# A change to a kernel

A Trainium2 kernel in raw Bass. Each change is traced through the code before it is run; then its result is given, and at the end why.

## The inputs

From the reference program:

~~~python
kernel_name = 'mk_flamingo_gated_d2_seqx_r8_c0b0f7'
~~~

The reference program's inputs, by name, type and shape:

~~~text
x: float32 [64, 64, 256]
ctx_512: float32 [64, 64, 64]
g_xattn: float32 [2]
g_ffn: float32 [2]
L0_ffn_gate_w: float32 [64, 256]
L0_ffn_gu_w: float32 [64, 128, 256]
L0_ffn_dp_w: float32 [64, 256, 64]
L0_ffn_sh_gate_w: float32 [64, 256]
L0_ffn_sh_up_w: float32 [64, 256]
L0_ffn_sh_down_w: float32 [256, 64]
L0_ffn_sh_gate1_w: float32 [1, 256]
L1_xattn_Wc: float32 [256, 256]
L1_xattn_bc: float32 [256]
L1_ffn_w_fc: float32 [1024, 256]
L1_ffn_w_proj: float32 [256, 1024]
~~~

## The kernel

This version passes the check below. Parts that the changes do not touch are left out, as marked.

~~~python
import numpy as np
import concourse.bass as bass
from concourse import mybir
ALU = mybir.AluOpType
ACT = mybir.ActivationFunctionType
AX = mybir.AxisListType
F32 = mybir.dt.float32
F16 = mybir.dt.float16
BF16 = mybir.dt.bfloat16
I32 = mybir.dt.int32
RMAX = bass.bass_isa.ReduceOp.max
P = 128
B, S, H = 64, 64, 256
C = 64
NT = B * S // P
G = 4
E, I = 64, 64
NPAIR = E // 2
CH = 512
NCH = B * S // CH
TPC = CH // P
KT = H // P
FF = 1024
NF = FF // P
# ... lines 25 to 50 left out
FLOOR = 1.5 * 2.0 ** 14
# ... lines 52 to 56 left out
FGRP = 4
NX = 4
# ... lines 59 to 145 left out
def chunks(eng, body):
    body(0, False, True)
    with eng.Fori(1, NCH - 1) as c:
        body(c, True, True)
    body(NCH - 1, True, False)
# ... lines 151 to 158 left out
def flamingo_block(nc, x_in, ctx, ctxT, gates, consts, wpairs, wsmall, wshdown, wc_in, bc_in, wfc_in, wproj_in, out):
    sb = lambda name, shape, dt=F32: nc.alloc_sbuf_tensor(name, shape, dt)
# ... lines 161 to 174 left out
    AM, HM, FS = sb("AM", [P, NT]), sb("HM", [P, NCH * NF // FGRP]), sb("FS", [P, 24])
# ... lines 176 to 233 left out
    row_mr = [a.rearrange("p (t c) -> p t c", c=2) for a in (HM[:, 0:8], HM[:, 8:16], FS[:, 2:10], FS[:, 10:18])]
# ... lines 235 to 257 left out
    cnt = FS[:, 0:NHALF]
# ... lines 259 to 288 left out
    R, HS = ([carve([CH]) for _ in range(4)] for _ in range(2))
    U8 = [carve([NF, CH], BF16) for _ in range(2)]
    assert used[0] <= 4 * 4 * CH
    used[0] = 4 * 4 * CH
    YO = [carve([2 * H]) for _ in range(2)]
    CX = [arena[:, n * 2 * CH:(n + 1) * 2 * CH] for n in range(NX)]
    UX = [arena[:, n * 2 * CH:(n + 1) * 2 * CH] for n in range(NX, 2 * NX)]
# ... lines 296 to 304 left out
    X8 = hb[:, 0:KT * NT * P].rearrange("p (k n) -> p k n", k=KT)
# ... lines 306 to 347 left out
    A = [{n: sem(f"{n}{layer}") for n in names if layer or n not in later} for layer in range(2)]
# ... lines 349 to 383 left out
    fnames = ("one", "tp_ready", "xf_ready", "am_done", "amx", "ams", "abs_ready", "c_done", "sx_ready", "u_done", "x8_ready",
              "wam", "was", "wabs", "wc_done", "wu_done", "w8_ready", "hm_done",
              "hr", "fs", "h_ready", "r_ready", "hs_ready", "hc_done", "hu_done", "y_ready", "y_done")
    F = {n: sem("f_" + n) for n in fnames}
    with nc.Block() as block:
# ... lines 389 to 396 left out
        def _(sp):
# ... lines 398 to 496 left out
            with sp.Fori(0, NCH) as c:
# ... lines 498 to 501 left out
            for i in range(2):
                sp.wait_ge(stored[i], 16 * NCH)
        @block.gpsimd
        def _(pool):
# ... lines 506 to 515 left out
            def rstd(slots, mean_var, shifted, dst, l, n, count):
                pool.tensor_tensor(shifted[:, slots, :], mean_var[:, slots, 1:2], epsilon[:, :].unsqueeze(1).to_broadcast([P, count, 1]), ALU.add).then_inc(l["ve"], 1)
                pool.wait_ge(l["ve"], n)
                pool.tensor_tensor(dst[:, slots, :], shifted[:, slots, :], neghalf[:, :].unsqueeze(1).to_broadcast([P, count, 1]), ALU.pow).then_inc(l["rs"], count)
            def attention(layer, a):
# ... lines 521 to 527 left out
                    pool.memset(one_row, 1.0).then_inc(F["one"], 1)
                for j in range(2):
                    pool.memset(VD[j].rearrange("p b w -> p (b w)"), 0.0).then_inc(a["vd_set"], 1)
                pool.wait_ge(a["vd_set"], 2)
                for j in range(2):
                    for b in range(2):
                        pool.tensor_copy(VD[j][:, b, 0:npair * w].rearrange("p (n w) -> p n w", w=w)[:, :, C:w],
                                         ones.rearrange("p (n k) -> p n k", k=nk)).then_inc(a["vd_set"], 1)
                def step(t, j):
                    if layer == 1:
                        post, pre = inside(t - 2), inside(t + 4)
                        if post:
                            pool.wait_ge(LND["mv"], STAT_BASE[3] + t - 1)
                        if pre:
                            pool.wait_ge(LNA["mv"], STAT_BASE[2] + t + 5)
                        slots = slice(j, 3 + j, 2) if post and pre else slice(2 + j, 3 + j) if post else slice(j, j + 1)
                        if post or pre:
                            rstd(slots, mv, ve, rs, LND, t + 5, post + pre)
                    if layer == 0 and inside(t, 0, HT):
                        for n in (2 * t, 2 * t + 1):
                            pool.wait_ge(whi_done, 2 * n + 2)
                            pool.tensor_tensor(gu_view(n, SW), stage[n % 2][0].rearrange("p m e i -> p e m i"), gu_view(n, 0), ALU.subtract).then_inc(wlo_done, 1)
                            pool.wait_ge(wlo_done, 2 * n + 1)
                            stand_alone(pool, side_v)
                            pool.tensor_tensor(RW[I:P, 2 * n:2 * n + 2, KT * P:SW], stage[n % 2][1][I:P],
                                               RW[I:P, 2 * n:2 * n + 2, KT * P:SW], ALU.subtract).then_inc(wlo_done, 1)
                            pool.wait_ge(wlo_done, 2 * n + 2)
                            stand_alone(pool, side_v)
                    if layer == 0 and inside(t + 4, 0, HT):
                        pool.wait_ge(LNA["mv"], t + 5)
                        slot = (t + 4) % 4
                        deviations(*(v[:, slot:slot + 1, :] for v in (mv, ve, rs)), 1)
                if layer == 0:
                    for t in range(-4, HT + 1):
                        step(t, t % 2)
                else:
                    pool.wait_ge(LNA["mv"], STAT_BASE[2] + 1)
                    rstd(slice(0, 1), mv, ve, rs, LND, 1, 1)
                    for t in range(-3, LAST + 1):
                        for n in range(5 * (t + 3), min(5 * (t + 4), 8 * HT)):
                            gather(8 * HT + n)
                        step(t, t % 2)
            def gather(n):
                t, k = n // 8, n % 8
                if n >= NYA:
                    pool.wait_ge(d_ya[n % NYA], 16 * (n // NYA))
                if n >= 16:
                    pool.wait_ge(M["cb"], n - 15)
                pool.indirect_dma_start(MINE[t // HT][t % 2][:, k, :], None, ys[t // HT],
                                        bass.IndirectOffsetOnAxis(ap=idx[:, t, k:k + 1], axis=0)).then_inc(d_ya[n % NYA], 16)
            attention(0, A[0])
            for part in range(NHALF):
                for q in range(NB):
                    pool.wait_ge(LND["mv"], HT * part + QT * (q + 1))
                    pool.wait_ge(LNA["rs"], HT * (2 * part + 1) + QT * q)
                    deviations(row_mr[q], ve, row_mr[q][:, :, 1:2], QT)
                for t in range(HT * part, HT * (part + 1)):
                    b, i = t // QT, t % QT
                    if t == QT:
                        pool.wait_ge(LNA["mv"], NT)
                        deviations(own_mr, ver_own, own_mr[:, :, 1:2], HT)
                    pool.wait_ge(R_["place"], place_at("index", b))
                    for n in range(t * 8, t * 8 + 8):
                        if n >= NSENT:
                            pool.wait_ge(sent[n % NSENT], 16 * (n // NSENT))
                        pool.indirect_dma_start(xs[part], bass.IndirectOffsetOnAxis(ap=at_row[part][:, t % HT, n % 8:n % 8 + 1], axis=0), ROW[b][:, i, :].bitcast(F32), None).then_inc(sent[n % NSENT], 16)
            for i in range(2):
                pool.wait_ge(d_ys[i], 16 * NG // 2)
            for n in range(8 * HT):
                gather(n)
            for i in range(2):
                pool.wait_ge(d_ys[i], 16 * NGG // 2)
# ... lines 600 to 605 stand in the diff
                pool.wait_ge(F["u_done"], c + 1)
                pool.tensor_tensor(X8[:, :, c * CH:(c + 1) * CH], ux.rearrange("p (k t) -> p k t", k=KT),
                                   cx.rearrange("p (k t) -> p k t", k=KT), ALU.subtract).then_inc(F["x8_ready"], 1)
        @block.scalar
        def _(act):
            def weight_magnitudes(n):
                act.wait_ge(F["was"], 4)
                if n >= 2:
                    act.wait_ge(F["w8_ready"], n - 1)
                src = (WF, WP)[n // 2][:, (n % 2) * 2 * CH:(n % 2 + 1) * 2 * CH]
                act.activation(CW8[n % 2], src, ACT.Abs, scale=FS[:, 18 + n // 2:19 + n // 2]).then_inc(F["wabs"], 1)
            act.wait_ge(d_small, 16 * 4)
            act.activation(tg[:, :], gate[:, :], ACT.Tanh).then_inc(tanh_done, 1)
            def high_keys(n):
                b0, b1 = PIECES[n]
                act.wait_ge(d_kt[min(n, 1)], 32)
                act.copy(KH[:, b0:b1, :].rearrange("p b t -> p (b t)"), KF[:, b0 * S:b1 * S]).then_inc(kt_hi, 1)
            high_keys(0)
            def attention(layer, a, part=0):
                nk, d, npair, w, nmx, nsc = attention_shape(layer)
                lo, hi = span(layer, part)
                within = lambda t: inside(t, lo, hi)
                def blocks(v, half):
                    at = v[half * S:(half + 1) * S, 0, half * d:(half + 1) * d]
                    return bass.AP(at.tensor, at.offset, [list(at.ap[0]), [4 * W0, 2], [w + 2 * d, npair], [1, d]])
                act.wait_ge(a["vd_set"], 6)
                if layer == 1:
                    act.wait_ge(d_ctx[0], 32 + 32)
                def exps(t, j, u):
                    n = t * 2 * nsc + u
                    back = 4 // (2 * nsc)
                    if past(t, back):
                        act.wait_ge(a["pv_ready"], t - back + 1)
                    act.wait_ge(a["sc_ready"], n + 1)
                    act.activation(EX[(u + (0 if nsc == 2 else 2 * j)) % 4], bank[4 + u % 2][:, :], ACT.Exp,
                                   scale=d ** -0.5).then_inc(a["ex_ready"], 1)
                def high_weights(n):
                    act.wait_ge(d_stage[n % 2], 48 * (n // 2 + 1))
                    act.copy(gu_view(n, 0), stage[n % 2][0].rearrange("p m e i -> p e m i")).then_inc(whi_done, 1)
                    act.copy(RW[:, 2 * n:2 * n + 2, KT * P:SW], stage[n % 2][1]).then_inc(whi_done, 1)
                def step(t, j):
                    if within(t):
                        for u in range(nsc):
                            exps(t, j, u)
                    if layer == 0 and part == 0 and within(t):
                        high_weights(2 * t)
                    if within(t):
                        for u in range(nsc, 2 * nsc):
                            exps(t, j, u)
                    if layer == 0 and part == 0 and within(t):
                        high_weights(2 * t + 1)
                    if within(t + 2):
                        if past(t, 0):
                            act.wait_ge(a["sc_ready"], (t + 1) * 2 * nsc)
                        act.wait_ge(a["t1_ready"], t + 3)
                        act.copy(Q1[j], bank[0][:, :].rearrange("p (g s) -> p g s", g=G)).then_inc(a["q_hi"], 1)
                    if within(t + 1):
                        act.wait_ge(a["t2_ready"], t + 2)
                        act.copy(Q2[1 - j][0:w], bank[1][0:w, :].rearrange("p (g s) -> p g s", g=G)).then_inc(a["q2_ready"], 1)
                    if layer == 1 and within(t - 1):
                        act.wait_ge(a["ont_ready"], t)
                        act.copy(ONT[1 - j], bank[7][:, 0:H].rearrange("p (k t) -> p k t", k=KT)).then_inc(a["onts_ready"], 1)
                    if within(t):
                        act.wait_ge(a["pv_ready"], t + 1)
                        if past(t, 1):
                            act.wait_ge(a["ot_ready"], t)
                        act.copy(PVS[0:w].rearrange("p g (b s) -> p g b s", b=2),
                                 bank[6][0:w, :].rearrange("p (b g s) -> p g b s", b=2, g=G)).then_inc(a["pvs_ready"], 1)
                    if within(t + 2):
                        if layer == 0 and t in (-2, 2, HT - 2):
                            act.wait_ge(d_ctx[t > 0], 64 if t > 2 else 32)
                        if layer == 1 and known(t) and t == 2:
                            act.wait_ge(d_ctx[1], 64 + 7 * 32)
                        if past(t, 0):
                            act.wait_ge(a["pv_ready"], t + 1)
                        for half in range(2):
                            act.copy(blocks(VD[j], half), V[half * S:(half + 1) * S, bass.ds((t + 2) * 2, 2), :]
                                     .rearrange("p b (n r) -> p b n r", r=2 * d)[:, :, :, half * d:(half + 1) * d]).then_inc(a["vd_ready"], 1)
# ... lines 684 to 698 left out
                    scattered(act, QT * (FRESH[b] + 1))
                act.copy(ROW[b][:, :, 0:H], XN).then_inc(R_["hi"], 1)
            def turned(b):
                for m in range(2):
                    act.wait_ge(R_["tp"], 2 * b + m + 1)
                    if b >= 1 and m == 0:
                        act.wait_ge(R_["lg"], b)
                        act.wait_ge(R_["gu"], b)
                    act.copy(XT[:, :, m * 2 * P:(m + 1) * 2 * P].rearrange("p n (i t) -> p n i t", i=2),
                             tpb[m].rearrange("p i n t -> p n i t")).then_inc(R_["xt"], 1)
            def shared_gate(b):
                act.wait_ge(R_["gu"], b + 1)
                if b >= 1:
                    act.wait_ge(R_["inner"], inner_at("low", b - 1))
                act.activation(INN[0:I], bank[5][0:I, :], ACT.Tanh, scale=0.5).then_inc(R_["sth"], 1)
            def exps_of(b):
                act.wait_ge(R_["top"], top_at("negated", b))
                if b >= 1:
                    act.wait_ge(R_["place"], place_at("weighted", b - 1))
                for i in range(QT):
                    mm = act.activation(EXL[:, i, :], LG[:, i, 0:E], ACT.Exp, bias=nv[:, i, :])
                mm.then_inc(R_["ex"], 1)
                if b >= 2:
                    act.wait_ge(R_["inner"], inner_at("gain", b - 2))
                act.activation(th[b % 2], LG[:, :, E:E + 1], ACT.Tanh, scale=0.5).then_inc(R_["ex"], 1)
            def shared_high(b):
                act.wait_ge(R_["inner"], inner_at("product", b))
                if b >= 1:
                    act.wait_ge(R_["sdn"], b)
                act.copy(SIH[0:I], INN[0:I]).then_inc(R_["sih"], 1)
            for part in range(NHALF):
                first, end = NB * part, NB * (part + 1)
                attention(0, A[0], part)
                act.wait_ge(A[0]["x_done"], HT * (part + 1))
                high(first)
                if part == 0:
                    act.wait_ge(d_route, 16 * 4)
                    act.copy(RW[:, E, 0:KT * P].rearrange("p (k w) -> p k w", k=KT), smf[:, :, E:E + 2 * I]).then_inc(R_["split"], 1)
                    act.copy(RW[:, E, KT * P:SW], shared).then_inc(R_["split"], 1)
                turned(first)
                for s in range(first + 1, end + 1):
                    if s < end:
                        high(s)
                    shared_gate(s - 1)
                    exps_of(s - 1)
                    if s < end:
                        turned(s)
                    shared_high(s - 1)
            def turned_rows(g):
                act.wait_ge(R_["tp"], TURNS + 2 * g + 1)
                if g == 1:
                    act.wait_ge(R_["table"], TABLE_DONE)
                if g >= 2:
                    act.wait_ge(M["gu"], (g - 2) * GT + 2)
                act.copy(XTP[g % 2][:, :, 0:2 * P].rearrange("p n (i t) -> p n i t", i=2), tpb[0].rearrange("p i n t -> p n i t")).then_inc(R_["xt"], 1)
            turned_rows(0)
            for g in range(NGG + 1):
                j = g % 2
                if g + 1 < NGG:
                    turned_rows(g + 1)
                if g < NGG:
                    act.wait_ge(M["gu"], (g + 1) * GT)
                    if g >= 2:
                        act.wait_ge(M["in"], g - 1)
                    act.activation(SL[j], gub[j][0:I, :], ACT.Silu).then_inc(M["sl"], 1)
                    act.wait_ge(M["in"], g + 1)
                    if g >= 2:
                        act.wait_ge(M["dn"], g - 1)
                    act.copy(IH[j][0:I], IN[j].rearrange("p (q t) -> p q t", q=GT)).then_inc(M["ih"], 1)
                if g >= 1:
                    i = g - 1
                    act.wait_ge(M["dn"], i + 1)
                    if i >= 2:
                        act.wait_ge(d_ys[i % 2], 16 * (i // 2))
                    act.copy(YS[i % 2][:, 2:4, :], yb[i % 2][1]).then_inc(M["ya"], 1)
            attention(1, A[1])
            act.wait_ge(F["ams"], 5)
            act.wait_ge(F["xf_ready"], NT)
            for c in range(NCH):
                if c >= NX:
                    act.wait_ge(F["x8_ready"], c - NX + 1)
                part = XF[:, :, c * CH:(c + 1) * CH]
                act.activation(CX[c % NX].rearrange("p (k t) -> p k t", k=KT), part, ACT.Abs, scale=FS[:, 17:18]).then_inc(F["abs_ready"], 1)
                if c >= 1:
                    act.activation(UX[c % NX].rearrange("p (k t) -> p k t", k=KT), part, ACT.Copy, scale=FS[:, 11:12]).then_inc(F["sx_ready"], 1)
            act.wait_ge(F["fs"], 1)
            def squares(c, j):
                def square(f):
                    n = c * NF + f
                    act.wait_ge(F["r_ready"], n + 1)
                    if past(c, 1) or f >= 4:
                        act.wait_ge(F["hu_done"], n - 3)
                    act.activation(HS[f % 4], R[f % 4], ACT.Square).then_inc(F["hs_ready"], 1)
                for f in range(NF):
                    if past(c, 1) or f >= 4:
                        act.wait_ge(F["hs_ready"], c * NF + f - 3)
                    act.wait_ge(F["h_ready"], NCH * NF // FGRP + c * NF + f + 1)
                    act.activation(R[f % 4], bank[f % 4][:, :], ACT.Relu, scale=FS[:, 22:23]).then_inc(F["r_ready"], 1)
                    if f:
                        square(f - 1)
                square(NF - 1)
            tiles(act, NCH, squares)
        @block.vector
        def _(dve):
            def low_keys(n):
                b0, b1 = PIECES[n]
                dve.wait_ge(kt_hi, n + 1)
                dve.tensor_tensor(KL[0:C, b0:b1, :].rearrange("p b t -> p (b t)"), KF[0:C, b0 * S:b1 * S],
                                  KH[0:C, b0:b1, :].rearrange("p b t -> p (b t)"), ALU.subtract).then_inc(kv_ready, 1)
            def stats(t, j, layer):
                n, l = STAT_BASE[layer] + t + 1, LNS[layer]
                dve.bn_stats(st[:, j, :], tile_x(t)).then_inc(l["stats"], 1)
                dve.wait_ge(l["stats"], n)
                stand_alone(dve, side_v)
                dve.bn_aggr(mv[:, j, :], st[:, j, :]).then_inc(l["mv"], 1)
            def norm(j, dst, src, done):
                mean, dev = (mv[:, j, 0:1], rs[:, j, :]) if j >= 0 else (own_mr[:, -1 - j, 0:1], own_mr[:, -1 - j, 1:2])
                for d in dst[:-1]:
                    dve.tensor_scalar(d, src, mean, dev, ALU.subtract, ALU.mult)
                dve.tensor_scalar(dst[-1], src, mean, dev, ALU.subtract, ALU.mult).then_inc(done, 1)
            def rooted(t):
                return min(t + 4, NT) + min(max(t - 2, 0), NT)
            def everywhere(dst, n, turns, done):
                dve.wait_ge(F["amx"], turns)
                dve.tensor_reduce(dst, bank[7][:, 0:n * P].rearrange("p (n t) -> p n t", n=n), AX.X, ALU.max).then_inc(done, 1)
            def biggest(dst, src, done):
                dve.tensor_reduce(dst, src, AX.X, ALU.max, apply_absolute_value=True).then_inc(done, 1)
            def weight_scales(s):
                if s == 0:
                    dve.wait_ge(d_wf, 32)
                    biggest(FS[:, 1:2], WF, F["wam"])
                elif s == 1:
                    biggest(FS[:, 2:3], WP, F["wam"])
                else:
                    everywhere(FS[:, 4:6], 2, 1, F["was"])
                    dve.wait_ge(F["was"], 1)
                    dve.tensor_scalar(FS[:, 9:11], FS[:, 4:6], 1.0 / FP8_MAX, 1e-6, ALU.mult, ALU.max).then_inc(F["was"], 1)
                    dve.wait_ge(F["was"], 2)
                    dve.reciprocal(FS[:, 12:14], FS[:, 9:11]).then_inc(F["was"], 1)
                    dve.wait_ge(F["was"], 3)
                    dve.tensor_scalar(FS[:, 18:20], FS[:, 12:14], GRID, None, ALU.mult).then_inc(F["was"], 1)
            def quantise(src, inv, cc, uu, n, kind):
                dve.wait_ge(F[{"w": "wabs", "": "abs_ready"}[kind]], n + 1)
                dve.tensor_scalar(cc, cc, FLOOR, None, ALU.max).then_inc(F[kind + "c_done"], 1)
                dve.wait_ge(F[kind + "c_done"], n + 1)
                dve.scalar_tensor_tensor(uu, src, inv, cc, ALU.mult, ALU.add).then_inc(F[kind + "u_done"], 1)
            def weight_rounding(n):
                part = slice((n % 2) * 2 * CH, (n % 2 + 1) * 2 * CH)
                src = (WF, WP)[n // 2][:, part]
                dst = (WF8, WP8)[n // 2].rearrange("p k f -> p (k f)")[:, part]
                quantise(src, FS[:, 12 + n // 2:13 + n // 2], CW8[n % 2], UW8[n % 2], n, "w")
                dve.wait_ge(F["wu_done"], n + 1)
                dve.tensor_tensor(dst, UW8[n % 2], CW8[n % 2], ALU.subtract).then_inc(F["w8_ready"], 1)
            def attention(layer, a, part=0):
                nk, d, npair, w, nmx, nsc = attention_shape(layer)
                lo, hi = span(layer, part)
                within = lambda t: inside(t, lo, hi)
                gpu = G // nmx
                ln = 0 if layer == 0 else 2
                if layer == 0 and part == 1:
                    dve.wait_ge(R_["sdn"], NB)
# ... lines 860 to 883 left out
                def later(t, m):
                    if layer == 1 and 0 <= 5 * (t + 1) + m < 8 * HT:
                        add(8 * HT + 5 * (t + 1) + m, 8 * NT)
                def step(t, j):
# ... lines 888 to 933 left out
                    if within(t - 1) and layer == 0:
                        dve.wait_ge(a["on_ready"], t)
                        dve.scalar_tensor_tensor(tile_x(t - 1), ON[1 - j], tg[:, 0:1], tile_x(t - 1), ALU.mult, ALU.add).then_inc(a["x_done"], 1)
                    if within(t + 2):
                        dve.wait_ge(a["q_hi"], t + 3)
                        dve.tensor_tensor(Q1[j][C:P], bank[0][C:P, :].rearrange("p (g s) -> p g s", g=G),
                                          Q1[j][C:P], ALU.subtract).then_inc(a["q_ready"], 1)
# ... lines 941 to 954 left out
                    if within(t - 1) and layer == 1:
                        dve.wait_ge(a["y_ready"], t)
                        dve.scalar_tensor_tensor(tile_x(t - 1), bank[1][:, 0:H], tg[:, 1:2], tile_x(t - 1), ALU.mult, ALU.add).then_inc(a["x_done"], 1)
# ... lines 958 to 981 left out
            def add(n, end):
                if 0 <= n < end:
# ... lines 984 to 987 left out
                    dve.scalar_tensor_tensor(tile_x(t), MINE[t // HT][t % 2][:, k, :], W8[:, t, k:k + 1], tile_x(t), ALU.mult, ALU.add).then_inc(M["cb"], 1)
            def normalise(b):
# ... lines 990 to 993 left out
                for i in range(QT):
                    t = QT * b + i
                    mm = dve.tensor_scalar(XN[:, i, :], tile_x(t), own[:, i, 0:1], own[:, i, 1:2], ALU.subtract, ALU.mult)
                mm.then_inc(LNA["out"], QT)
            def low(b):
                dve.wait_ge(R_["hi"], b + 1)
                dve.tensor_tensor(ROW[b][:, :, H:2 * H], XN, ROW[b][:, :, 0:H], ALU.subtract).then_inc(R_["lo"], 1)
            def shared_inner(b):
                dve.wait_ge(R_["sth"], b + 1)
                dve.scalar_tensor_tensor(INN[0:I], INN[0:I], 1.0, bank[5][0:I, :], ALU.add, ALU.mult).then_inc(R_["inner"], 1)
                dve.wait_ge(R_["inner"], inner_at("gate", b))
                dve.tensor_tensor(INN[0:I], bank[5][I:P, :], INN[0:I], ALU.mult).then_inc(R_["inner"], 1)
            def shared_low(b):
# ... lines 1007 to 1010 left out
                dve.tensor_tensor(SIL[0:I], INN[0:I], SIH[0:I], ALU.subtract).then_inc(R_["inner"], 1)
            def shared_gain(b):
                dve.wait_ge(R_["ex"], 2 * b + 2)
                dve.tensor_scalar(sg[b % 2], th[b % 2], 1.0, quarter, ALU.add, ALU.mult).then_inc(R_["inner"], 1)
            def shared_out(b):
                dve.wait_ge(R_["sdn"], b + 1)
                dve.wait_ge(R_["inner"], inner_at("gain", b))
                for i in range(QT):
                    t = QT * b + i
                    mm = dve.scalar_tensor_tensor(tile_x(t), bank[6 + i // 2][:, i % 2 * H:(i % 2 + 1) * H], sg[b % 2][:, i, :], tile_x(t), ALU.mult, ALU.add)
# ... lines 1021 to 1023 left out
            def top(b):
# ... lines 1025 to 1042 left out
                dve.tensor_reduce(MS, MK.rearrange("p i e -> p e i"), AX.X, ALU.add).then_inc(R_["top"], 1)
                dve.wait_ge(R_["top"], top_at("spread", b))
                dve.tensor_tensor(SUM[1 - b % 2], before(b), MS, ALU.add).then_inc(R_["top"], 1)
            def places(b):
# ... lines 1047 to 1052 left out
                dve.scalar_tensor_tensor(own, bank[4][:, 0:QT * E].rearrange("p (i e) -> p i e", i=QT), 1.0, MK, ALU.add, ALU.mult).then_inc(R_["place"], 1)
# ... lines 1054 to 1058 left out
                dve.tensor_scalar(at_row[part][:, t0:t0 + QT, :], p8, -1.0, None, ALU.add).then_inc(R_["place"], 1)
            def weights(b):
# ... lines 1061 to 1063 left out
                dve.tensor_reduce(su, MR, AX.X, ALU.add).then_inc(R_["place"], 1)
# ... lines 1065 to 1069 left out
                dve.tensor_tensor(KEY, EM, MR, ALU.add).then_inc(R_["place"], 1)
                dve.wait_ge(R_["place"], place_at("key", b))
                dve.tensor_tensor(REST, KEY, EM, ALU.subtract).then_inc(R_["place"], 1)
# ... lines 1073 to 1076 left out
                dve.tensor_tensor(REST, MR, REST, ALU.subtract).then_inc(R_["place"], 1)
                dve.wait_ge(R_["place"], place_at("rest", b))
                dve.scalar_tensor_tensor(REST, REST, FINE, EM, ALU.mult, ALU.add).then_inc(R_["place"], 1)
# ... lines 1080 to 1083 left out
                dve.tensor_scalar(e8, k8, 0.5, -0.25, ALU.mult, ALU.add).then_inc(R_["place"], 1)
                dve.wait_ge(R_["place"], place_at("half", b))
                dve.tensor_scalar(e8, e8, WHOLE, None, ALU.add).then_inc(R_["place"], 1)
                dve.wait_ge(R_["place"], place_at("whole", b))
                dve.tensor_scalar(e8, e8, WHOLE, 2.0, ALU.subtract, ALU.mult).then_inc(R_["place"], 1)
                dve.wait_ge(R_["place"], place_at("twice", b))
                dve.tensor_tensor(k8, k8, e8, ALU.subtract).then_inc(R_["place"], 1)
                dve.tensor_tensor(l8, l8, e8, ALU.subtract).then_inc(R_["place"], 1)
# ... lines 1092 to 1095 left out
                dve.scalar_tensor_tensor(own, l8, 1.0 / FINE, k8, ALU.mult, ALU.add).then_inc(R_["place"], 1)
                dve.wait_ge(R_["place"], place_at("sum8", b))
                dve.scalar_tensor_tensor(own, own, tg[:, 2:3], ri.to_broadcast([P, QT, 8]), ALU.mult, ALU.mult).then_inc(R_["place"], 1)
            for part in range(NHALF):
# ... lines 1100 to 1111 left out
                dve.tensor_tensor(small_l[:, :, 0:E], smf[:, :, 0:E], small_h[:, :, 0:E], ALU.subtract).then_inc(R_["small"], 1)
                dve.tensor_tensor(small_l[:, :, E:E + 1], smf[:, :, E + 2 * I:E + 2 * I + 1], small_h[:, :, E:E + 1], ALU.subtract).then_inc(R_["small"], 1)
                dve.tensor_scalar(quarter, tg[:, 2:3], 0.25, None, ALU.mult).then_inc(R_["small"], 1)
                if part == 0:
                    dve.wait_ge(R_["split"], 2)
                    dve.tensor_tensor(RW[:, E, SW:EW].rearrange("p (k w) -> p k w", k=KT), smf[:, :, E:E + 2 * I],
                                      RW[:, E, 0:KT * P].rearrange("p (k w) -> p k w", k=KT), ALU.subtract).then_inc(R_["split"], 1)
                    dve.tensor_tensor(RW[I:P, E, KT * P:SW], shared[I:P], RW[I:P, E, KT * P:SW], ALU.subtract).then_inc(R_["split"], 1)
# ... lines 1120 to 1145 left out
            dve.tensor_tensor(cnt[0:E], cnt[0:E], tcv("ebase")[0:E].to_broadcast([E, NHALF]), ALU.subtract).then_inc(R_["cn"], 1)
# ... lines 1147 to 1150 left out
            dve.tensor_reduce(ntw[0:E], GTC[0:E], AX.X, ALU.add).then_inc(R_["table"], 1)
# ... lines 1152 to 1154 left out
            dve.scalar_tensor_tensor(padf[0:E], ntw[0:E], float(P), cnt[0:E], ALU.mult, ALU.subtract).then_inc(R_["table"], 1)
            dve.wait_ge(R_["est"], 1)
            dve.tensor_copy(endc[0:E], bank[4][0:E, 0:NHALF]).then_inc(R_["table"], 1)
            dve.tensor_tensor(OFF, bank[5][:, 0:NHALF * E].rearrange("p (h e) -> p h e", h=NHALF), rcv("base").unsqueeze(1).to_broadcast([P, NHALF, E]),
                              ALU.subtract).then_inc(R_["table"], 1)
            dve.wait_ge(R_["table"], NHALF + 5)
            dve.tensor_tensor(offc[0:E], endc[0:E], ntw[0:E], ALU.subtract).then_inc(R_["table"], 1)
# ... lines 1162 to 1167 left out
            dve.tensor_tensor(OH[0:E], AB[0:E], AT[0:E], ALU.subtract).then_inc(R_["table"], 1)
            dve.wait_ge(R_["est"], 3)
            for h in range(NHALF):
                dve.scalar_tensor_tensor(RO[0:1, h, :], bank[7][0:1, h * TILES:(h + 1) * TILES], -1.0, tcv("t128")[0:1], ALU.mult, ALU.add).then_inc(R_["table"], 1)
            est = bank[6][0:1, 0:NHALF * TILES].rearrange("p (h n) -> p h n", h=NHALF)
            dve.tensor_scalar(TAB[0:1, :, 0, :], est, float(E - 1), None, ALU.min).then_inc(R_["table"], 1)
            dve.wait_ge(R_["table"], 4 * NHALF + 9)
            dve.scalar_tensor_tensor(RO[0:1], est, float(RS), RO[0:1], ALU.mult, ALU.add).then_inc(R_["table"], 1)
            dve.wait_ge(R_["table"], 4 * NHALF + 10)
            dve.tensor_scalar(TAB[0:1, :, 1, :], RO[0:1], float(E * RS), None, ALU.min).then_inc(R_["table"], 1)
            for h in range(NHALF):
                own = P1[h]
                dve.scalar_tensor_tensor(own, OFF[:, h:h + 1, :].to_broadcast([P, HT, E]), float(P), own, ALU.mult, ALU.add).then_inc(R_["table"], 1)
            dve.wait_ge(R_["table"], 5 * NHALF + 11)
            for t in range(NT):
                dve.max(P8[:, t, :], P1[t // HT][:, t % HT, :]).then_inc(R_["table"], 1)
            dve.wait_ge(R_["table"], MAXED)
            dve.tensor_scalar(TILE_OF, P8, 1.0 / P, -0.5 - 0.5 / P, ALU.mult, ALU.add).then_inc(R_["table"], 1)
            dve.tensor_scalar(GROUP_OF, P8, 0.25 / P, -0.5 - 0.125 / P, ALU.mult, ALU.add).then_inc(R_["table"], 1)
            dve.wait_ge(R_["table"], MAXED + 1)
            dve.tensor_scalar(TILE_OF, TILE_OF, WHOLE, None, ALU.add).then_inc(R_["table"], 1)
            dve.wait_ge(R_["table"], MAXED + 2)
            dve.tensor_scalar(GROUP_OF, GROUP_OF, WHOLE, None, ALU.add).then_inc(R_["table"], 1)
            dve.wait_ge(R_["table"], MAXED + 3)
            dve.tensor_scalar(TILE_OF, TILE_OF, WHOLE, None, ALU.subtract).then_inc(R_["table"], 1)
            dve.wait_ge(R_["table"], MAXED + 4)
            dve.tensor_scalar(GROUP_OF, GROUP_OF, WHOLE, None, ALU.subtract).then_inc(R_["table"], 1)
            dve.wait_ge(R_["table"], MAXED + 5)
            dve.scalar_tensor_tensor(TILE_OF, TILE_OF, (1.0 - P * GT) / GT, P8, ALU.mult, ALU.add).then_inc(R_["table"], 1)
            dve.wait_ge(R_["table"], MAXED + 7)
            dve.scalar_tensor_tensor(GROUP_OF, GROUP_OF, P - 1.0, TILE_OF, ALU.mult, ALU.add).then_inc(R_["table"], 1)
            dve.wait_ge(R_["table"], MAXED + 8)
            dve.wait_ge(d_fill, FILLS)
            dve.tensor_scalar(idx[:, :, :], GROUP_OF, float(GT), -float(GT), ALU.mult, ALU.add).then_inc(R_["table"], 1)
            dve.wait_ge(R_["table"], TABLE_DONE)
            for j in range(2):
                dve.memset(IL[j][I:P], 0.0)
            def turned_rows(g):
                dve.wait_ge(R_["tp"], TURNS + 2 * g + 2)
                if g >= 2:
                    dve.wait_ge(M["gu"], (g - 1) * GT)
                dve.tensor_copy(XTP[g % 2][:, :, 2 * P:4 * P].rearrange("p n (i t) -> p n i t", i=2), tpb[1].rearrange("p i n t -> p n i t")).then_inc(M["xd"], 1)
            turned_rows(0)
            for g in range(NGG + 1):
                j = g % 2
                if g + 1 < NGG:
                    turned_rows(g + 1)
                add(3 * (g - FIRST_ADD), 8 * HT)
                if g < NGG:
                    dve.wait_ge(M["sl"], g + 1)
                    if g >= 2:
                        dve.wait_ge(M["ih"], g - 1)
                        dve.wait_ge(M["il"], g - 1)
                    dve.tensor_tensor(IN[j], gub[j][I:P, :], SL[j], ALU.mult).then_inc(M["in"], 1)
                add(3 * (g - FIRST_ADD) + 1, 8 * HT)
                if g >= 1:
                    i = g - 1
                    dve.wait_ge(M["dn"], i + 1)
                    if i >= 2:
                        dve.wait_ge(d_ys[i % 2], 16 * (i // 2))
                    dve.tensor_copy(YS[i % 2][:, 0:2, :], yb[i % 2][0]).then_inc(M["ye"], 1)
                add(3 * (g - FIRST_ADD) + 2, 8 * HT)
                if g < NGG:
                    dve.wait_ge(M["ih"], g + 1)
                    if g >= 2:
                        dve.wait_ge(M["dn"], g - 1)
                    dve.tensor_copy(IH[j][I:P], IH[j][0:I]).then_inc(M["ih2"], 1)
                    dve.tensor_tensor(IL[j][0:I], IN[j].rearrange("p (q t) -> p q t", q=GT), IH[j][0:I], ALU.subtract).then_inc(M["il"], 1)
            attention(1, A[1])
            dve.wait_ge(F["am_done"], NT)
            biggest(FS[:, 0:1], AM[:, :], F["am_done"])
            everywhere(FS[:, 3:4], 1, 2, F["ams"])
            dve.wait_ge(F["ams"], 1)
            dve.tensor_scalar(FS[:, 8:9], FS[:, 3:4], 1.0 / FP8_MAX, 1e-6, ALU.mult, ALU.max).then_inc(F["ams"], 1)
            dve.wait_ge(F["ams"], 2)
            dve.reciprocal(FS[:, 11:12], FS[:, 8:9]).then_inc(F["ams"], 1)
            dve.wait_ge(F["ams"], 3)
# ... lines 1245 to 1261 stand in the diff
                    dve.tensor_reduce(HM[:, n:n + 1], bank8[:, half * FGRP * CH:(half + 1) * FGRP * CH], AX.X, ALU.max).then_inc(F["hm_done"], 1)
            dve.wait_ge(F["hm_done"], 2 * NCH)
            dve.tensor_reduce(FS[:, 6:7], HM[:, :], AX.X, ALU.max).then_inc(F["hr"], 1)
            everywhere(FS[:, 7:8], 1, 3, F["ams"])
            dve.wait_ge(F["ams"], 6)
            dve.tensor_scalar(FS[:, 20:21], FS[:, 7:8], 0.0, FS[:, 16:17], ALU.max, ALU.mult).then_inc(F["ams"], 1)
            dve.wait_ge(F["ams"], 7)
            dve.tensor_scalar(FS[:, 21:22], FS[:, 20:21], 1.0 / ROOT_MAX, 1e-3, ALU.mult, ALU.max).then_inc(F["ams"], 1)
            dve.wait_ge(F["ams"], 8)
            dve.reciprocal(FS[:, 20:21], FS[:, 21:22]).then_inc(F["ams"], 1)
            dve.wait_ge(F["ams"], 9)
            dve.tensor_tensor(FS[:, 22:23], FS[:, 20:21], FS[:, 16:17], ALU.mult).then_inc(F["fs"], 1)
            dve.tensor_scalar(FS[:, 15:16], FS[:, 21:22], FS[:, 21:22], FS[:, 10:11], ALU.mult, ALU.mult).then_inc(F["ams"], 1)
            dve.wait_ge(F["ams"], 10)
            dve.tensor_scalar(FS[:, 23:24], FS[:, 15:16], tg[:, 3:4], None, ALU.mult).then_inc(F["ams"], 1)
            dve.wait_ge(F["ams"], 11)
            def rounding(c, j):
                for f in range(NF):
                    n = c * NF + f
                    dve.wait_ge(F["hs_ready"], n + 1)
                    cc = H8[j][:, f, :]
                    if f == 0 and past(c, 2):
                        dve.wait_ge(F["y_ready"], (c - 1) * 2)
                    dve.tensor_scalar(cc, HS[f % 4], SHORT_GRID, SHORT_FLOOR, ALU.mult, ALU.max).then_inc(F["hc_done"], 1)
                    dve.wait_ge(F["hc_done"], n + 1)
                    dve.tensor_tensor(U8[j][:, f, :], HS[f % 4], cc, ALU.subtract).then_inc(F["hu_done"], 1)
                if past(c, 1):
                    finish(c - 1, 1 - j)
            def finish(c, j):
                for i in range(2):
                    dve.wait_ge(F["y_ready"], 2 * c + i + 1)
                    if past(c, 1):
                        dve.wait_ge(stored[i], 16 * c)
                    dve.scalar_tensor_tensor(YO[i], bank[4 + 2 * j + i][:, :], FS[:, 23:24],
                                             x[:, bass.ds(c * TPC + 2 * i, 2), :].rearrange("p a h -> p (a h)"),
                                             ALU.mult, ALU.add).then_inc(F["y_done"], 1)
            tiles(dve, NCH, rounding)
            finish(NCH - 1, (NCH - 1) % 2)
        @block.tensor
        def _(pe):
            def attention(layer, a, part=0):
                nk, d, npair, w, nmx, nsc = attention_shape(layer)
                lo, hi = span(layer, part)
                within = lambda t: inside(t, lo, hi)
                gpu = G // nmx
                if layer == 0:
                    pe.wait_ge(d_small, 16 * 4)
                ln = HT * part if layer == 0 else OUT_BASE
                def maxima(t, j, u):
                    n = t * nmx + u
                    if past(t, 1) or u >= 2:
                        pe.wait_ge(a["mx_done"], n - 1)
                    for g in range(gpu):
                        for b in range(2):
                            mm = pe.matmul(bank[2 + u % 2][b * S:(b + 1) * S, g * nk * S:(g + 1) * nk * S],
                                           Q1[j][:, u * gpu + g, b * S:(b + 1) * S], KD1[j][:, b, 0:nk * S],
                                           start=True, stop=True)
                    mm.then_inc(a["mx_ready"], 1)
                def scores(t, j, u):
                    n = t * 2 * nsc + u
                    if past(t, 1) or u >= 2:
                        pe.wait_ge(a["ex_ready"], n - 1)
                    b, first = u // nsc, 2 * (u % nsc)
                    for p in range(2):
                        o = bank[4 + u % 2][:, p * 256:(p + 1) * 256]
                        kc = slice((first + p) * P, (first + p + 1) * P)
                        pe.matmul(o, KD1[j][:, b, kc], Q1[j][:, :, b * S:(b + 1) * S], start=True, stop=False)
                        mm = pe.matmul(o, KD2[j][0:w, b, kc], Q2[j][0:w, :, b * S:(b + 1) * S], start=False, stop=True)
                    mm.then_inc(a["sc_ready"], 1)
                def values(t, j, b):
                    if b == 0:
                        pe.wait_ge(a["vd_ready"], 2 * t + 2)
                        if past(t, 1):
                            pe.wait_ge(a["pvs_ready"], t)
                    pe.wait_ge(a["ex_ready"], t * 2 * nsc + (b + 1) * nsc)
                    for p in range(npair):
                        e = EX[(b * nsc + p // 2 + (0 if nsc == 2 else 2 * j)) % 4]
                        mm = pe.matmul(bank[6][0:w, b * 256:(b + 1) * 256], VD[j][:, b, p * w:(p + 1) * w],
                                       e[:, (p % 2) * 256:(p % 2 + 1) * 256], start=(p == 0), stop=(p == npair - 1))
                    if b == 1:
                        mm.then_inc(a["pv_ready"], 1)
                def step(t, j):
                    if within(t + 1):
                        pe.wait_ge(a["q_ready"], t + 2)
                        pe.wait_ge(a["kd_ready"], t + 2)
                        for u in range(nmx // 2):
                            maxima(t + 1, 1 - j, u)
                    if within(t):
                        pe.wait_ge(a["q2_ready"], t + 1)
                        pe.wait_ge(a["kl_ready"], t + 1)
                        for u in range(nsc):
# ... lines 1353 to 1415 left out
                    if layer == 1 and known(t) and t == -1:
                        pe.wait_ge(F["wam"], 2)
                        for n in range(2):
                            mm = pe.transpose(bank[7][:, n * P:(n + 1) * P], FS[:, 1 + n:2 + n].to_broadcast([P, P]), ident)
# ... lines 1420 to 1575 left out
            spread(FS[:, 0:1])
            pe.wait_ge(F["ams"], 1)
            pe.wait_ge(F["w8_ready"], 4)
            def hidden(c, f, at):
                for k in range(KT):
                    mm = pe.matmul(bank[at][:, :], WF8[:, k, f * P:(f + 1) * P], X8[:, k, bass.ds(c * CH, CH)],
                                   start=(k == 0), stop=(k == KT - 1))
                return mm
            def first_pass(c, j):
                pe.wait_ge(F["x8_ready"], c + 1)
# ... lines 1586 to 1611 left out
            tiles(pe, NCH, first_pass)
            pe.wait_ge(F["hr"], 1)
            spread(FS[:, 6:7])
            tiles(pe, NCH, second_pass)
            c, j = NCH - 1, (NCH - 1) % 2
# ... lines 1617 to 1662 left out
~~~

## The check

Each version is built for the chip and then run in the instruction-level simulator with its race detector on. The run must end, and the outputs must be finite and agree with the reference within bounds. A version can fail by a data race, a semaphore race, a deadlock, NaN or inf, wrong values, a read of memory that it has not written, or a refusal by the build. The simulator fills memory that was never written with NaN and refuses most reads of bytes that still belong to an earlier tile. The race detector takes semaphore waits and drains, with what follows from them, as order. Queue order serves between TensorE's matmuls and transposes, except in the row-tile case below; on another engine it does not order a compute instruction's write after an earlier compute instruction's read, whatever the distance. It also counts as data races, when nothing orders them, two engines on one PSUM bank and 32-partition quadrant, reads included; two matmuls from different row tiles of one tiling mode into one bank and quadrant; and two Pool instructions in which different Q7 cores both read or both write the same 16 partitions, the cores being counted from each operand's start partition. A wait on an engine's compute instruction covers its earlier compute instructions. Most reads of SBUF or PSUM bytes last written under another tensor's name are refused, padding included.

## Change 1, to the kernel above

~~~diff
--- before.py
+++ after.py
@@ -600,6 +600,9 @@
             attention(1, A[1])
             for c in range(1, NCH):
                 cx, ux = CX[c % NX], UX[c % NX]
+                pool.wait_ge(F["x8_ready"], c)
+                pool.wait_ge(F["abs_ready"], c + 1)
+                pool.tensor_scalar(cx, cx, FLOOR, None, ALU.max).then_inc(F["c_done"], 1)
                 pool.wait_ge(F["sx_ready"], c)
                 pool.wait_ge(F["c_done"], c + 1)
                 pool.tensor_tensor(ux, ux, cx, ALU.add).then_inc(F["u_done"], 1)
@@ -1245,17 +1248,11 @@
             dve.tensor_scalar(FS[:, 17:18], FS[:, 11:12], GRID, None, ALU.mult).then_inc(F["ams"], 1)
             dve.tensor_tensor(FS[:, 16:17], FS[:, 8:9], FS[:, 9:10], ALU.mult).then_inc(F["ams"], 1)
             dve.wait_ge(F["ams"], 5)
-            def grid_x(c):
-                dve.wait_ge(F["abs_ready"], c + 1)
-                dve.tensor_scalar(CX[c % NX], CX[c % NX], FLOOR, None, ALU.max).then_inc(F["c_done"], 1)
             both = lambda ap: ap.rearrange("p (k t) -> p k t", k=KT)
             quantise(XF[:, :, 0:CH], FS[:, 11:12], both(CX[0]), both(UX[0]), 0, "")
             dve.wait_ge(F["u_done"], 1)
             dve.tensor_tensor(X8[:, :, 0:CH], both(UX[0]), both(CX[0]), ALU.subtract).then_inc(F["x8_ready"], 1)
-            grid_x(1)
             for c in range(NCH):
-                if c + 2 < NCH:
-                    grid_x(c + 2)
                 for half in range(2):
                     n = 2 * c + half
                     dve.wait_ge(F["h_ready"], n + 1)
~~~

### Trace

1. Hunk 1 (Pool, loop `for c in range(1, NCH)`): adds a wait on `F["x8_ready"]` >= c, a wait on `F["abs_ready"]` >= c+1, and an in-place `tensor_scalar` max with FLOOR on `CX[c % NX]`, incrementing `F["c_done"]`. Hunk 2 (Vector): removes `grid_x`, its `abs_ready` wait and its `c_done` increment, the call `grid_x(1)` and the calls `grid_x(c + 2)`. Buffers: CX, 4 slots of [P, 1024] fp32. Semaphores: `abs_ready`, `c_done`, `x8_ready`.

2. Counts. NCH = 64*64/512 = 8. `c_done`: Vector's `quantise(..., 0, "")` gives 1, Pool's c = 1..7 gives 7, total 8 as before. `x8_ready`: Vector 1 for chunk 0, Pool 7. `u_done`: Vector 1, Pool 7. `abs_ready`: Scalar 8. `sx_ready`: 7.

3. Does `c_done` now have two unordered incrementers? Vector raises it to 1, and itself waits `c_done` >= 1 before the `scalar_tensor_tensor`. Pool at c = 1 first waits `x8_ready` >= 1. The only increment that can meet this is Vector's chunk-0 subtract, since Pool's own first comes later. That subtract follows the `u_done` >= 1 wait, whose producer follows the `c_done` >= 1 wait. So Vector's increment precedes Pool's first one, and its wait has passed already. The new first wait is what orders the two engines' increments.

4. The same question for `u_done` and `x8_ready`: Pool's `u_done` increment at c = 1 follows `x8_ready` >= 1, which follows Vector's wait `u_done` >= 1. Vector's `x8_ready` increment precedes Pool's. Both close on that wait.

5. Trips by hand. c = 1: `x8_ready` >= 1 from Vector; `abs_ready` >= 2 from Scalar's c = 0, 1; max on CX[1]; `c_done` becomes 2. `sx_ready` >= 1; `c_done` >= 2 orders the add after the max; add writes UX[1]; `u_done` 2; wait 2; subtract; `x8_ready` 2. c = 4: `x8_ready` >= 4 holds after Pool's c = 3; `abs_ready` >= 5 needs Scalar's c = 4, which waits `x8_ready` >= 4-4+1 = 1. c = 7: `x8_ready` >= 7 after c = 6; `abs_ready` >= 8 needs Scalar's c = 7 with `x8_ready` >= 4. No cycle arises.

6. Slot reuse: does Scalar's Abs into CX[0] at c = 4 race with Vector's chunk-0 reads? It waits `x8_ready` >= 1, raised by the last reader of CX[0] and UX[0]. For CX[1] at c = 5 it waits `x8_ready` >= 2, Pool's subtract for c = 1. A wait on that instruction covers the earlier Pool ones, including the new max. Ordered.

7. Does the max write CX after Abs is complete? `abs_ready` >= c+1 comes only from Scalar's abs activations, counted in order, so chunk c's Abs has finished. The later Copy into UX is covered by `sx_ready` >= c.

8. Is the Pool instruction legal? CX is an SBUF arena slice, fp32, [P, 1024]; FLOOR is an immediate of 24576; the op is single-source max. Pool elementwise already runs `tensor_tensor`, `memset` and `tensor_copy`; max with an immediate involves no PSUM. The Trainium skill's GPSIMD page rules out PSUM operands, and none is here. Cross-core reads do not arise: each core handles its own 16 partitions, in-place and starting at partition 0.

9. Vector's removed waits: did `abs_ready` protect anything later on Vector? After chunk 0 Vector reads bank8 under `h_ready` and writes HM and FS. FS[:, 6:7], FS[:, 7:8] and FS[:, 20:24] are new columns; Scalar's reads of FS[:, 17:18] and FS[:, 11:12] use columns not rewritten there. HM's earlier `row_mr` use lies in the Pool and Vector phase of layer 0, before `attention(1)`. FS[:, 15:16] is not read by Scalar.

10. Arena reuse: R, HS, U8 share the arena with CX and UX. U8 writes and R writes in the second pass: Scalar waits `fs` >= 1, which follows `hm_done` 16. The last reduce waits on `h_ready`, which the tensor engine raises after `x8_ready` >= 8, hence after every Pool access. Vector's U8 writes wait on `hs_ready`, later still. Closed by `pe.wait_ge(F["x8_ready"], c + 1)`. The increment of `h_ready` lies in left-out lines.

11. Does another reader use `c_done`? The printed lines show only the Vector quantise and Pool. Values are unchanged: max(|x|*scale, FLOOR) is identical on either engine in fp32.

12. Deadlock with Vector's first-pass reduces: Pool no longer depends on Vector beyond chunk 0, so dependence shrinks.

13. Weighing: no fault found. The riskiest new access is Pool's in-place max on CX beside Vector's chunk-0 `c_done` increment; `pool.wait_ge(F["x8_ready"], c)` closes it. The forecast is a pass.

Verdict before the run: it passes the check (chance of passing: 90 in 100).

### Result

The version passed the check.

## Why change 1 passed

A near version was refused by the build:

~~~text
ValueError: I-6387: Engine Pool is invalid for TensorScalarPtr instruction. Must be DVE. A scalar_tensor_tensor runs only on the Vector engine (DVE), and the compiler refuses the program. Use nc.vector.scalar_tensor_tensor
  line 1653, in kernel: flamingo_block(nc, args["x"], args["ctx"], args["ctxT"], (args["g_xattn"], args["g_ffn"]), args["consts"],
  line 504, in flamingo_block: @block.gpsimd
  line 604, in _: pool.scalar_tensor_tensor(ux, cx, FLOOR, ux, ALU.max, ALU.add).then_inc(F["u_done"], 1)
~~~

From that version to this one (the hunks that bear on the fault; 4 others are left out):

~~~diff
--- before.py
+++ after.py
@@ -601,9 +601,13 @@
             for c in range(1, NCH):
                 cx, ux = CX[c % NX], UX[c % NX]
+                pool.wait_ge(F["x8_ready"], c)
+                pool.wait_ge(F["abs_ready"], c + 1)
+                pool.tensor_scalar(cx, cx, FLOOR, None, ALU.max).then_inc(F["c_done"], 1)
                 pool.wait_ge(F["sx_ready"], c)
-                pool.scalar_tensor_tensor(ux, cx, FLOOR, ux, ALU.max, ALU.add).then_inc(F["u_done"], 1)
+                pool.wait_ge(F["c_done"], c + 1)
+                pool.tensor_tensor(ux, ux, cx, ALU.add).then_inc(F["u_done"], 1)
                 pool.wait_ge(F["u_done"], c + 1)
-                pool.scalar_tensor_tensor(X8[:, :, c * CH:(c + 1) * CH], cx.rearrange("p (k t) -> p k t", k=KT), FLOOR,
-                                          ux.rearrange("p (k t) -> p k t", k=KT), ALU.max, ALU.subtract).then_inc(F["x8_ready"], 1)
+                pool.tensor_tensor(X8[:, :, c * CH:(c + 1) * CH], ux.rearrange("p (k t) -> p k t", k=KT),
+                                   cx.rearrange("p (k t) -> p k t", k=KT), ALU.subtract).then_inc(F["x8_ready"], 1)
         @block.scalar
         def _(act):
~~~

Moving the max to Pool gives `F["c_done"]` two incrementing engines. Vector's `quantise(..., 0, "")` still raises it to 1 and waits on that value; Pool raises it for chunks 1 to 7. The line that keeps this ordered is `pool.wait_ge(F["x8_ready"], c)`: at c = 1 only Vector's chunk-0 subtract can meet it, and that follows Vector's own `c_done` and `u_done` waits. `pool.wait_ge(F["abs_ready"], c + 1)` puts the max after Scalar's Abs, and `pool.wait_ge(F["c_done"], c + 1)` puts the add after the max. From chunk to chunk, Scalar's `act.wait_ge(F["x8_ready"], c - NX + 1)` holds a slot's next Abs until the subtract of the slot's previous chunk is done, which is Vector's for chunk 0 and Pool's after it.

The other place to break was the build. The near version fused max and add into `pool.scalar_tensor_tensor(ux, cx, FLOOR, ux, ALU.max, ALU.add)`, and the message states the rule: a `scalar_tensor_tensor` runs only on the Vector engine. This version uses `pool.tensor_scalar` with one immediate and `pool.tensor_tensor`, and the build took both. The near version stopped at the build, so its run says nothing about the order of the semaphores.

On a chip. No chip run of this version is shown, and a pass in the simulator leaves that open.

The trace in hindsight. The forecast was right. Steps 3 to 7 decided it: the `x8_ready` wait separates the two engines' `c_done` increments, and the `abs_ready` wait guards the max. Step 8 settled legality partly by analogy with other Pool operations; the pass confirms that `tensor_scalar` with an immediate builds on Pool.

Step 10 holds: Vector raises `fs` after `dve.wait_ge(F["hm_done"], 2 * NCH)`, which is 16; its `h_ready` link rested on left-out lines, as it said.

Step 9 is false in "FS[:, 6:7], FS[:, 7:8] and FS[:, 20:24] are new columns": `row_mr` earlier used FS[:, 2:10], so columns 6 and 7 are reused.

To carry over. When an elementwise step moves to Pool and its semaphore keeps an increment on the old engine, check for a wait that orders the two engines' increments, and check that the operation exists on Pool: the build refuses `scalar_tensor_tensor` there.
